# A change to a kernel

A Trainium2 kernel in Tile. Each change is traced through the code before it is run; then its result is given, and at the end why.

## The inputs

From the reference program:

~~~python
kernel_name = 'mk_cond_seq_d2_seqx_r2_9f001e'
~~~

The reference program's inputs, by name, type and shape:

~~~text
x: float32 [8, 512, 512]
cond_1024: float32 [8, 512]
mask_BxSxSx11_ik0: int32 [8, 512, 512, 11]
L0_cond_W_self: float32 [512, 1024]
L0_cond_b_self: float32 [512]
L0_cond_w_bias: float32 [11]
L0_cond_b_bias: float32 []
L0_cond_Wq: float32 [2, 512, 512]
L0_cond_bq: float32 [2, 512]
L0_cond_Wk: float32 [2, 512, 512]
L0_cond_bk: float32 [2, 512]
L0_cond_Wout: float32 [2, 16, 32, 512]
L0_cond_bout: float32 [2, 512]
L1_cond_ln_g: float32 [512]
L1_cond_ln_b: float32 [512]
L1_cond_Wg: float32 [512, 512]
L1_cond_bg: float32 [512]
L1_cond_Wb: float32 [512, 512]
L1_cond_bb: float32 [512]
L1_cond_Wqkv: float32 [1536, 512]
L1_cond_bqkv: float32 [1536]
L1_cond_Wp: float32 [512, 512]
L1_cond_bp: float32 [512]
L1_cond_W1: float32 [2048, 512]
L1_cond_b1: float32 [2048]
L1_cond_W2: float32 [512, 2048]
L1_cond_b2: float32 [512]
~~~

## The kernel

This version passes the check below.

~~~python
import math
from contextlib import ExitStack
import concourse.bass as bass
import concourse.tile as tile
from concourse import mybir
from concourse.masks import make_identity
from concourse._compat import with_exitstack
F32 = mybir.dt.float32
BF16 = mybir.dt.bfloat16
I32 = mybir.dt.int32
AF = mybir.ActivationFunctionType
ALU = mybir.AluOpType
AX = mybir.AxisListType
PSUM = bass.MemoryType.PSUM
DRAM = bass.MemoryType.DRAM
B, N, F = 8, 512, 512
P = 128
C = N // P
H = 16
DH = F // H
HG = H // 4
NG = 20
D2 = 2 * NG
HM = H * D2
KB = HM // P
L = 11
BH = B // 2
MH = BH * NG
BIG = 9000000000000000.0
EPS = 1e-05
COLS = ["bk0", "bk1", "bq0", "bq1", "bg", "bb", "ln_g", "ln_b", "b_q", "b_k"]
ROW_BP, ROW_BV, ROW_BOUT, ROW_SELF = 0, 1, 2, 4
@with_exitstack
def graph_then_self_attention(ctx: ExitStack, tc: tile.TileContext, x, cond_t, adj, w_self_t, wq, wk_t,
                              wout_t, wg_t, wb_t, wqkv_t, wp_t, cols, rows, edge, out):
    nc = tc.nc
    def blocks(ap):
        return ap.rearrange("(c p) f -> p c f", p=P)
    const = ctx.enter_context(tc.tile_pool(name="const", bufs=1))
    dram = ctx.enter_context(tc.tile_pool(name="dram", bufs=1, space=DRAM))
    ident = const.tile([P, P], F32, name="ident")
    make_identity(nc, ident)
    vec = const.tile([P, len(COLS), C], F32, name="vec")
    col = {name: vec[:, i, :] for i, name in enumerate(COLS)}
    edge_bc = const.tile([P, L + 1], F32, name="edge_bc")
    minus_half = const.tile([P, C], F32, name="minus_half")
    nc.vector.memset(minus_half, -0.5)
    gates_t = const.tile([P, 2, C, B], F32, name="gates_t")
    gates = dram.tile([B, 2, F], F32, name="gates")
    mid = dram.tile([B, N, F], F32, name="mid")
    c_d = dram.tile([B, 6, F], BF16, name="c_d")
    q_d = dram.tile([B, 3, HM], BF16, name="q_d")
    vo_d = dram.tile([B, 2, NG, F], F32, name="vo_d")
    with ExitStack() as l0:
        w0 = l0.enter_context(tc.tile_pool(name="w0", bufs=1))
        xp = l0.enter_context(tc.tile_pool(name="xp", bufs=3))
        two = l0.enter_context(tc.tile_pool(name="two", bufs=2))
        three = l0.enter_context(tc.tile_pool(name="three", bufs=3))
        pro = l0.enter_context(tc.tile_pool(name="pro", bufs=1))
        wring = l0.enter_context(tc.tile_pool(name="wring", bufs=4))
        ps = l0.enter_context(tc.tile_pool(name="ps0", bufs=4, space=PSUM))
        ps_p = l0.enter_context(tc.tile_pool(name="ps_p", bufs=2, space=PSUM))
        l0.enter_context(tc.manual_schedule())
        def bank(name):
            return ps.tile([P, 512], F32, tag="bank", name=name)
        def pair(name):
            return ps_p.tile([P, 2, 512], F32, tag="pair", name=name)
        def weight(name, src):
            t = wring.tile([P, C, F], F32, tag="w", name=name)
            nc.sync.dma_start(t, blocks(src))
            return t
        cond_sb = pro.tile([P, C, B], F32, name="cond_sb")
        nc.sync.dma_start(cond_sb, blocks(cond_t))
        x_kv = wring.tile([MH, 2, F], F32, tag="w", name="x_kv")
        for i in range(2):
            for b in range(BH):
                nc.sync.dma_start(x_kv[NG * b:NG * (b + 1), i, :], x[BH * i + b, 0:NG, :])
        wc = weight("wc", w_self_t[F:2 * F, :])
        ws = w0.tile([P, C, F], F32, name="ws")
        nc.sync.dma_start(ws, blocks(w_self_t[0:F, :]))
        nc.sync.dma_start(vec, cols.rearrange("p (k c) -> p k c", c=C))
        nc.sync.dma_start(edge_bc, edge.partition_broadcast(P))
        def room(name):
            return w0.tile([P, 3 * C * HM], F32, tag="kq3", name=name)
        early = room("early")
        cw = early[:B + 1, 0:F]
        nc.sync.dma_start(cw[B:B + 1, :], rows[ROW_SELF:ROW_SELF + 1, :])
        X = {}
        def load_x(b):
            X[b] = xp.tile([P, C, F], F32, tag="x", name=f"x_{b}")
            nc.sync.dma_start(X[b], blocks(x[b]))
        load_x(0)
        A1, WK = {}, {}
        def load_a1(half, c, i):
            a1 = pro.tile([MH, P // 2, L], I32, tag="a1", bufs=3, name=f"a1_{half}_{c}_{i}")
            at = c * P + i * (P // 2)
            for b in range(BH):
                nc.gpsimd.dma_start(a1[NG * b:NG * (b + 1)], adj[BH * half + b, 0:NG, at:at + P // 2, :])
            A1[half, c, i] = a1
        for d in range(2):
            WK[d] = weight(f"wk{d}", wk_t[d])
        ones = const.tile([1, P], F32, name="ones")
        nc.vector.memset(ones, 1.0)
        ones_b = const.tile([3, P], BF16, name="ones_b")
        nc.vector.memset(ones_b, 1.0)
        head = pro.tile([P, 4], F32, name="head")
        nc.vector.memset(head, 0.0)
        for j in range(4):
            nc.vector.memset(head[DH * j:DH * (j + 1), j:j + 1], 1.0)
        def edges(src, parts, n, mask, bias, tag):
            total = pro.tile([P, n], F32, tag=f"{tag}_total", name=f"{tag}_total") if tag == "e1" else \
                two.tile([P, n], F32, tag=f"{tag}_total", bufs=1, name=f"{tag}_total")
            nc.vector.tensor_reduce(total[:parts], src, AX.X, ALU.add)
            nc.vector.tensor_scalar(mask, total[:parts], 0.0, None, ALU.is_gt)
            prod = pro.tile([P, n, L], F32, tag=f"{tag}_prod", name=f"{tag}_prod") if tag == "e1" else \
                two.tile([P, n, L], F32, tag=f"{tag}_prod", bufs=1, name=f"{tag}_prod")
            nc.vector.tensor_tensor(prod[:parts], src, edge_bc[:parts, None, 0:L].to_broadcast([parts, n, L]), ALU.mult)
            nc.vector.tensor_reduce(total[:parts], prod[:parts], AX.X, ALU.add)
            nc.vector.tensor_scalar(bias, total[:parts], edge_bc[:parts, L:L + 1], None, ALU.add)
        mask1 = w0.tile([P, B, C, NG], F32, name="mask1")
        add1 = w0.tile([P, B, C, NG], F32, name="add1")
        def incoming(half, c):
            both = pro.tile([MH, 2, P], F32, tag="both", name=f"both_{half}_{c}")
            for i in range(2):
                load_a1(half, c, i)
            for i in range(2):
                at = slice(i * P // 2, (i + 1) * P // 2)
                edges(A1[half, c, i], MH, P // 2, both[:, 0, at], both[:, 1, at], "e1")
            pt = bank(f"pt_{half}_{c}")
            for i, dst in enumerate((mask1, add1)):
                nc.tensor.transpose(pt[:, i * P:i * P + MH], both[:, i, :], ident[:MH, :MH])
                nc.scalar.copy(dst[:, BH * half:BH * (half + 1), c, :],
                               pt[:, i * P:i * P + MH].rearrange("p (b m) -> p b m", b=BH))
        def three_terms(src, terms, rest):
            left = src
            for i in range(3):
                nc.vector.tensor_copy(terms[:, i], left)
                if i < 2:
                    nc.vector.tensor_tensor(rest, left, terms[:, i], ALU.subtract)
                    left = rest
        pcw = bank("pcw")
        for k in range(C):
            nc.tensor.matmul(pcw[:B, :], cond_sb[:, k, :], wc[:, k, :], start=(k == 0), stop=(k == C - 1))
        nc.scalar.copy(cw[:B, :], pcw[:B, :])
        c_terms = early[:B + 1, 2 * F:2 * F + 3 * F // 2].bitcast(BF16).rearrange("p (i n) -> p i n", i=3)
        three_terms(cw, c_terms, early[:B + 1, F:2 * F])
        for i in range(3):
            nc.sync.dma_start(c_d[:, i, :], c_terms[0:B, i, :])
            for b in range(B):
                nc.sync.dma_start(c_d[b:b + 1, 3 + i, :], c_terms[B:B + 1, i, :])
        c_all = early[:6, 4 * F:8 * F].bitcast(BF16).rearrange("p (b n) -> p b n", b=B)
        nc.sync.dma_start(c_all, c_d.rearrange("b i n -> i b n"))
        def live_rows(src, parts, n, dst, name):
            sums = two.tile([P, n, 1], F32, tag=f"sums{n}", name=f"sums_{name}")
            nc.vector.tensor_reduce(sums[:parts], src, AX.X, ALU.add)
            lt = two.tile([P, n, 6], F32, tag=f"lt{n}", name=f"lt_{name}")
            nc.gpsimd.memset(lt, 1.0)
            nc.vector.tensor_scalar(lt[:parts, :, 0:3], sums[:parts].to_broadcast([parts, n, 3]), 0.0, None, ALU.not_equal)
            pl = bank(f"pl_{name}")
            for c in range(n):
                nc.tensor.transpose(pl[:6, c * parts:(c + 1) * parts], lt[:parts, c, :], ident[:parts, :parts])
            nc.scalar.copy(dst, pl[:6, :n * parts])
        vtk = early[:, 8 * F:8 * F + 2 * C * MH].rearrange("p (c m) -> p c m", c=C)
        for i in range(2):
            pv = bank(f"pvk_{i}")
            for f in range(C):
                nc.tensor.transpose(pv[:, f * MH:(f + 1) * MH], x_kv[:, i, f * P:(f + 1) * P], ident[:MH, :MH])
            (nc.scalar.copy if i else nc.vector.tensor_copy)(
                vtk[:, :, i * MH:(i + 1) * MH], pv[:, :C * MH].rearrange("p (f m) -> p f m", f=C))
        live_kv = pro.tile([6, 2 * MH], BF16, name="live_kv")
        live_rows(x_kv, MH, 2, live_kv, "kv")
        VT, LIVE, SF, CR, QR = {}, {}, {}, {}, {}
        def turn_x(b, f):
            if f == 0:
                VT[b] = two.tile([P, C, N], F32, tag="vt", bufs=1, name=f"vt_{b}")
            pv = bank(f"pv_{b}_{f}")
            for c in range(C):
                nc.tensor.transpose(pv[:, c * P:(c + 1) * P], X[b][:, c, f * P:(f + 1) * P], ident)
            nc.scalar.copy(VT[b][:, f, :], pv)
        def live_of(b):
            CR[b] = two.tile([6, F], BF16, tag="c_row", name=f"c_row_{b}")
            nc.sync.dma_start(CR[b], c_d[b])
            LIVE[b] = two.tile([6, N], BF16, tag="live", name=f"live_{b}")
            live_rows(X[b], P, C, LIVE[b], f"{b}")
        def self_feat(b, f):
            if f == 0:
                SF[b] = two.tile([P, C, N], F32, tag="sf", name=f"sf_{b}")
            psf = bank(f"psf_{b}_{f}")
            cut = slice(f * P, (f + 1) * P)
            for k in range(C):
                nc.tensor.matmul(psf, ws[:, k, cut], VT[b][:, k, :], start=(k == 0), stop=False)
            nc.tensor.matmul(psf, CR[b][:, cut], LIVE[b], start=False, stop=True)
            (nc.scalar.copy if f % 2 else nc.vector.tensor_copy)(SF[b][:, f, :], psf)
        sfk = pro.tile([P, C, 2 * MH], F32, name="sfk")
        psk = [pair(f"psk_{i}") for i in range(2)]
        for f in range(C):
            o = psk[f // 2][:, f % 2, :2 * MH]
            cut = slice(f * P, (f + 1) * P)
            for k in range(C):
                nc.tensor.matmul(o, ws[:, k, cut], vtk[:, k, :], start=(k == 0), stop=False)
        for f in range(C):
            for b in range(B):
                at = slice(b * NG, (b + 1) * NG)
                nc.tensor.matmul(psk[f // 2][:, f % 2, at], c_all[:, b, f * P:(f + 1) * P], live_kv[:, at],
                                 start=False, stop=(b == B - 1))
            if f % 2:
                nc.vector.tensor_copy(sfk[:, f - 1:f + 1, :], psk[f // 2][:, :, :2 * MH])
        live_of(0)
        for f in range(C):
            turn_x(0, f)
        load_x(1)
        for f in range(C):
            self_feat(0, f)
        kt = pro.tile([P, 2, HG, 2 * MH], F32, name="kt")
        later = room("later")
        bout = later[:1, 4 * HM * 2:4 * HM * 2 + 2 * F].rearrange("p (d n) -> p d n", d=2)
        nc.sync.dma_start(bout, rows[ROW_BOUT:ROW_BOUT + 2, :].unsqueeze(0))
        nk = B * HG * D2
        kqb = later[:4, 0:nk]
        for d in range(2):
            for g2 in range(2):
                pk = pair(f"pk_{d}_{g2}")
                for g in (2 * g2, 2 * g2 + 1):
                    o = pk[:, g % 2, :2 * MH]
                    for k in range(C):
                        nc.tensor.matmul(o, WK[d][:, k, g * P:(g + 1) * P], sfk[:, k, :], start=(k == 0), stop=(k == C - 1))
                    nc.vector.tensor_scalar(kt[:, d, g, :], o, col[f"bk{d}"][:, g:g + 1], 1.0 / math.sqrt(DH), ALU.add, ALU.mult)
        for d in range(2):
            bqh = pro.tile([P, HG, 4], F32, tag="bqh", bufs=2, name=f"bqh_{d}")
            for g in range(HG):
                nc.vector.tensor_scalar(bqh[:, g, :], head, col[f"bq{d}"][:, g:g + 1], None, ALU.mult)
            pb = pair(f"pb_{d}")
            for g in range(HG):
                nc.tensor.matmul(pb[:4, g // 2, (g % 2) * 2 * MH:(g % 2 + 1) * 2 * MH], bqh[:, g, :], kt[:, d, g, :],
                                 start=True, stop=True)
            for g in range(HG):
                nc.scalar.copy(kqb.rearrange("p (b g e) -> p b g e", b=B, g=HG)[:, :, g, d * NG:(d + 1) * NG],
                               pb[:4, g // 2, (g % 2) * 2 * MH:(g % 2 + 1) * 2 * MH].rearrange("p (b m) -> p b m", b=B))
        q_terms = later[:4, 2 * nk:2 * nk + 3 * nk // 2].bitcast(BF16).rearrange("p (i n) -> p i n", i=3)
        three_terms(kqb, q_terms, later[:4, nk:2 * nk])
        for i in range(3):
            for j in range(4):
                nc.sync.dma_start(q_d[:, i].rearrange("b (g j e) -> b g j e", g=HG, j=4)[:, :, j, :].unsqueeze(0),
                                  q_terms[j:j + 1, i, :].rearrange("p (b g e) -> p b g e", b=B, g=HG))
        KQ = {}
        def keys(half):
            wq_sb = [weight(f"wq{d}_{half}", wq[d]) for d in range(2)]
            most = room(f"kq3_{half}").rearrange("p (b f e) -> p b f e", b=3, f=C)
            last = two.tile([P, C, HM], F32, tag="kq1", name=f"kq1_{half}")
            for i in range(3):
                KQ[BH * half + i] = most[:, i]
            KQ[BH * half + 3] = last
            n = 0
            for f in range(C):
                for d in range(2):
                    pq = [pair(f"pq_{half}_{f}_{d}_{i}") for i in range(2)]
                    for g in range(HG):
                        for j in range(4):
                            on = slice(DH * j, DH * (j + 1))
                            nc.tensor.matmul(pq[j // 2][:, j % 2, g * MH:(g + 1) * MH], wq_sb[d][on, g, f * P:(f + 1) * P],
                                             kt[on, d, g, half * MH:(half + 1) * MH], start=True, stop=True)
                    for j in range(4):
                        src = pq[j // 2][:, j % 2, :HG * MH].rearrange("p (g b m) -> p g b m", g=HG, b=BH)
                        n += 1
                        copy = nc.scalar.copy if n % 2 else nc.vector.tensor_copy
                        copy(most[:, :, f, :].rearrange("p b (g j e) -> p g j b e", g=HG, j=4)[:, :, j, :, d * NG:(d + 1) * NG],
                             src[:, :, 0:3, :])
                        copy(last[:, f, :].rearrange("p (g j e) -> p g j e", g=HG, j=4)[:, :, j, d * NG:(d + 1) * NG],
                             src[:, :, 3, :])
        vo = w0.tile([P, 2, KB, P], F32, name="vo")
        nc.gpsimd.memset(vo, 0.0)
        WO = {}
        def out_weights(d, half):
            if half == 0:
                WO[d] = weight(f"wo{d}", wout_t[d])
            pw = bank(f"pw_{d}_{half}")
            for k in range(C):
                nc.tensor.matmul(pw[:MH, :], sfk[:, k, half * MH:(half + 1) * MH], WO[d][:, k, :], start=(k == 0), stop=False)
            nc.tensor.matmul(pw[:MH, :], ones[:, :MH], bout[:, d, :], start=False, stop=True)
            vot = pro.tile([MH, F], F32, tag="vot", bufs=2, name=f"vot_{d}_{half}")
            nc.scalar.copy(vot, pw[:MH, :])
            for b in range(BH):
                nc.sync.dma_start(vo_d[BH * half + b, d], vot[NG * b:NG * (b + 1), :])
        def load_vo(b):
            src = vo_d[b].rearrange("d m f -> (d m) f")
            for h in range(H):
                r, end = h * D2, (h + 1) * D2
                while r < end:
                    i = r // P
                    to = min(end, (i + 1) * P)
                    at = DH * h - 96 * i
                    nc.sync.dma_start(vo[r - i * P:to - i * P, b % 2, i, at:at + DH],
                                      src[r - h * D2:to - h * D2, DH * h:DH * (h + 1)])
                    r = to
        MASK, ADD = {}, {}
        def outgoing(b):
            QR[b] = two.tile([3, HM], BF16, tag="q_row", name=f"q_row_{b}")
            nc.sync.dma_start(QR[b], q_d[b])
            m0 = two.tile([P, C, NG], F32, tag="m0", bufs=1, name=f"m0_{b}")
            s0 = two.tile([P, C, NG], F32, tag="s0", bufs=1, name=f"s0_{b}")
            for i in range(2):
                on = slice(2 * i, 2 * i + 2)
                a0 = two.tile([P, 2, NG * L], I32, tag="a0", name=f"a0_{b}_{i}")
                nc.gpsimd.dma_start(a0, adj[b, i * N // 2:(i + 1) * N // 2, 0:NG, :].rearrange("(c p) m l -> p c (m l)", p=P))
                edges(a0.rearrange("p c (m l) -> p (c m) l", l=L), P, 2 * NG,
                      m0[:, on].rearrange("p c m -> p (c m)"), s0[:, on].rearrange("p c m -> p (c m)"), "e0")
            MASK[b] = two.tile([P, C, 2, NG], F32, tag="mask", name=f"mask_{b}")
            ADD[b] = two.tile([P, C, 2, NG], F32, tag="add", name=f"add_{b}")
            for d, (m, s) in enumerate(((m0, s0), (mask1[:, b], add1[:, b]))):
                nc.gpsimd.tensor_copy(MASK[b][:, :, d, :], m)
                far = two.tile([P, C, NG], F32, tag="far", bufs=1, name=f"far_{b}_{d}")
                nc.gpsimd.tensor_scalar(far, m, 1.0, BIG, ALU.subtract, ALU.mult)
                nc.gpsimd.tensor_tensor(ADD[b][:, :, d, :], s, far, ALU.add)
        T, WT = {}, {}
        def scores0(b, c):
            cut = slice(c * P, (c + 1) * P)
            pss = pair(f"pss_{b}_{c}")
            for i in range(2):
                on = slice(i * HM // 2, (i + 1) * HM // 2)
                o = pss[:, i, :HM // 2]
                for k in range(C):
                    nc.tensor.matmul(o, SF[b][:, k, cut], KQ[b][:, k, on], start=(k == 0), stop=False)
                nc.tensor.matmul(o, ones_b, QR[b][:, on], start=False, stop=True)
            t = three.tile([P, H, D2], F32, tag="t", name=f"t_{b}_{c}")
            nh = H // 2
            for i in range(2):
                nc.vector.tensor_tensor(t[:, i * nh:(i + 1) * nh], pss[:, i, :HM // 2].rearrange("p (h e) -> p h e", h=nh),
                                        MASK[b][:, c, None].rearrange("p o d m -> p o (d m)").to_broadcast([P, nh, D2]), ALU.mult)
            nc.gpsimd.tensor_tensor(t, t, ADD[b][:, c, None].rearrange("p o d m -> p o (d m)").to_broadcast([P, H, D2]), ALU.add)
            T[b, c] = t
        def softmax0(b, c):
            t = T[b, c]
            tv = t.rearrange("p h (d m) -> p (h d) m", d=2)
            top = three.tile([P, 2 * H, 1], F32, tag="top", name=f"top_{b}_{c}")
            nc.vector.tensor_reduce(top, tv, AX.X, ALU.max)
            nc.gpsimd.tensor_tensor(tv, tv, top.to_broadcast([P, 2 * H, NG]), ALU.subtract)
            nc.scalar.activation(tv, tv, AF.Exp)
            den = three.tile([P, 2 * H, 1], F32, tag="den", name=f"den_{b}_{c}")
            nc.vector.tensor_reduce(den, tv, AX.X, ALU.add)
            nc.vector.reciprocal(den, den)
            nc.gpsimd.tensor_tensor(tv, tv, den.to_broadcast([P, 2 * H, NG]), ALU.mult)
        def turn_weights(b, c):
            flat = T[b, c].rearrange("p h e -> p (h e)")
            pt = pair(f"ptw_{b}_{c}").rearrange("p a n -> p (a n)")
            for i in range(KB):
                nc.tensor.transpose(pt[:, i * P:(i + 1) * P], flat[:, i * P:(i + 1) * P], ident)
            wt = two.tile([P, KB, P], F32, tag="wt", name=f"wt_{b}_{c}")
            nc.scalar.copy(wt, pt[:, :KB * P].rearrange("p (i n) -> p i n", i=KB))
            WT[b, c] = wt
        def result0(b, c):
            cut = slice(c * P, (c + 1) * P)
            po = bank(f"po_{b}_{c}")
            for g in range(HG):
                nc.tensor.matmul(po[:, g * P:(g + 1) * P], SF[b][:, g, cut], ident, is_transpose=True, start=(g == 0), stop=False)
            for i in range(KB):
                nc.tensor.matmul(po[:, 96 * i:96 * i + P], WT[b, c][:, i, :], vo[:, b % 2, i, :], start=False, stop=(i == KB - 1))
            nc.vector.scalar_tensor_tensor(X[b][:, c, :], po, 0.0, X[b][:, c, :], ALU.max, ALU.add)
            nc.scalar.dma_start(mid[b, c * P:(c + 1) * P, :], X[b][:, c, :])
        def gate_vectors():
            pg = bank("pg")
            for i, (src, name) in enumerate(((wg_t, "wg"), (wb_t, "wb"))):
                w = weight(name, src)
                for f in range(C):
                    at = (i * C + f) * B
                    for k in range(C):
                        nc.tensor.matmul(pg[:, at:at + B], w[:, k, f * P:(f + 1) * P], cond_sb[:, k, :],
                                         start=(k == 0), stop=(k == C - 1))
            gb = pro.tile([P, 2, C, B], F32, name="gb")
            for i, name in enumerate(("bg", "bb")):
                nc.vector.tensor_tensor(gb[:, i], pg[:, i * C * B:(i + 1) * C * B].rearrange("p (c b) -> p c b", b=B),
                                        col[name].unsqueeze(2).to_broadcast([P, C, B]), ALU.add)
            for i, name in enumerate(("ln_g", "ln_b")):
                nc.vector.tensor_tensor(gates_t[:, i], gb[:, 0], col[name].unsqueeze(2).to_broadcast([P, C, B]), ALU.mult)
            nc.vector.tensor_tensor(gates_t[:, 1], gates_t[:, 1], gb[:, 1], ALU.add)
            for i in range(2):
                pr = bank(f"pr_{i}")
                for f in range(C):
                    nc.tensor.transpose(pr[:B, f * P:(f + 1) * P], gates_t[:, i, f, :], ident)
                gate_rows = pro.tile([B, F], F32, tag="vot", bufs=2, name=f"gate_rows_{i}")
                nc.scalar.copy(gate_rows, pr[:B, :])
                nc.sync.dma_start(gates[:, i, :], gate_rows)
        for c in range(C):
            incoming(0, c)
        for d in range(2):
            for half in range(2):
                out_weights(d, half)
        keys(0)
        load_vo(0)
        outgoing(0)
        live_of(1)
        for f in range(C):
            turn_x(1, f)
        load_x(2)
        slots = [(b, c) for b in range(B) for c in range(C)]
        scores0(*slots[0])
        softmax0(*slots[0])
        scores0(*slots[1])
        for n, (b, c) in enumerate(slots):
            if n + 1 < len(slots):
                softmax0(*slots[n + 1])
            if n + 2 < len(slots):
                scores0(*slots[n + 2])
            turn_weights(b, c)
            if c < 2 and b + 1 < B:
                for f in (2 * c, 2 * c + 1):
                    self_feat(b + 1, f)
            if c >= 2 and b + 2 < B:
                for f in (2 * (c - 2), 2 * (c - 2) + 1):
                    turn_x(b + 2, f)
            result0(b, c)
            if c == 0 and b + 1 < B:
                outgoing(b + 1)
            if c == 1:
                if b + 1 < B:
                    load_vo(b + 1)
                if b + 2 < B:
                    live_of(b + 2)
            if c == C - 1 and b + 3 < B:
                load_x(b + 3)
            if b < 2 and c >= 2:
                incoming(1, 2 * b + c - 2)
            if b == 2 and c == 0:
                gate_vectors()
            if b == 3 and c == 1:
                keys(1)
    att_scale = 1.0 / math.sqrt(F)
    w1 = ctx.enter_context(tc.tile_pool(name="w1", bufs=1, reuse_waits="tile"))
    xq = ctx.enter_context(tc.tile_pool(name="xq", bufs=3, reuse_waits="tile"))
    zh = ctx.enter_context(tc.tile_pool(name="zh", bufs=1, reuse_waits="tile"))
    qkp = ctx.enter_context(tc.tile_pool(name="qkp", bufs=10, reuse_waits="tile"))
    vp = ctx.enter_context(tc.tile_pool(name="vp", bufs=2, reuse_waits="tile"))
    aop = ctx.enter_context(tc.tile_pool(name="aop", bufs=6, reuse_waits="tile"))
    gp = ctx.enter_context(tc.tile_pool(name="gp", bufs=1, reuse_waits="tile"))
    op = ctx.enter_context(tc.tile_pool(name="op", bufs=2, reuse_waits="tile"))
    ep = ctx.enter_context(tc.tile_pool(name="ep", bufs=8, reuse_waits="tile"))
    tp = ctx.enter_context(tc.tile_pool(name="tp", bufs=5, reuse_waits="tile"))
    small = ctx.enter_context(tc.tile_pool(name="small", bufs=4, reuse_waits="tile"))
    ps_s = ctx.enter_context(tc.tile_pool(name="ps_s1", bufs=2, space=PSUM))
    ps_g = ctx.enter_context(tc.tile_pool(name="ps_g1", bufs=3, space=PSUM))
    ps_a = ctx.enter_context(tc.tile_pool(name="ps_a1", bufs=1, space=PSUM))
    def bank(name):
        return ps_g.tile([P, 512], F32, tag="bank", name=name)
    wqkv = [w1.tile([P, C, F], F32, tag=f"wqkv{i}", name=f"wqkv{i}") for i in range(3)]
    for i in range(3):
        nc.sync.dma_start(wqkv[i], blocks(wqkv_t[i]))
    wp = w1.tile([P, C, F], F32, name="wp")
    nc.sync.dma_start(wp, blocks(wp_t))
    row_bc = w1.tile([P, 2, F], F32, name="row_bc")
    nc.sync.dma_start(row_bc, rows[0:2, :].partition_broadcast(P))
    def statistics(src, n, name):
        mv = small.tile([P, n, 2], F32, tag=f"mv{n}", name=f"mv_{name}")
        for i in range(n):
            st = small.tile([P, 6], F32, tag="st", name=f"st_{name}_{i}")
            nc.vector.bn_stats(st, src[:, i, :])
            nc.vector.bn_aggr(mv[:, i, :], st)
        rstd = small.tile([P, n], F32, tag=f"rstd{n}", name=f"rstd_{name}")
        nc.vector.tensor_scalar(rstd, mv[:, :, 1], EPS, None, ALU.add)
        nc.gpsimd.tensor_tensor(rstd, rstd, minus_half[:, :n], ALU.pow)
        return mv, rstd
    X, Z, HT, Q, K, V, AO, GATE = {}, {}, {}, {}, {}, {}, {}, {}
    def fetch(b):
        X[b] = xq.tile([P, C, F], F32, tag="xq", name=f"xq_{b}")
        nc.sync.dma_start(X[b], blocks(mid[b]))
    def norm(b):
        mv, rstd = statistics(X[b], C, f"{b}")
        Z[b] = zh.tile([P, C, F], F32, tag="z", name=f"z_{b}")
        for c in range(C):
            nc.vector.tensor_scalar(Z[b][:, c, :], X[b][:, c, :], mv[:, c, 0:1], rstd[:, c:c + 1], ALU.subtract, ALU.mult)
        nc.gpsimd.tensor_tensor(X[b], X[b], row_bc[:, ROW_BP:ROW_BP + 1, :].to_broadcast([P, C, F]), ALU.add)
    def turn(b, f):
        if f == 0:
            HT[b] = zh.tile([P, C, N], F32, tag="ht", name=f"ht_{b}")
        pz = bank(f"pz_{b}_{f}")
        for c in range(C):
            nc.tensor.transpose(pz[:, c * P:(c + 1) * P], Z[b][:, c, f * P:(f + 1) * P], ident)
        nc.scalar.activation(HT[b][:, f, :], pz, AF.Identity, bias=gates_t[:, 1, f, b:b + 1], scale=gates_t[:, 0, f, b:b + 1])
    class Group:
        def __init__(self, name, stationary, moving, after):
            self.name, self.stationary, self.moving, self.after = name, stationary, moving, after
        def half(self, n):
            if n == 0:
                self.out = bank(self.name)
            for k in (2 * n, 2 * n + 1):
                nc.tensor.matmul(self.out, self.stationary(k), self.moving(k), start=(k == 0), stop=(k == C - 1))
            if n == 1:
                self.after(self.out)
    def q_or_k(b, i, f):
        def after(out):
            dst = qkp.tile([P, N], F32, tag="qk", name=f"{'qk'[i]}_{b}_{f}")
            nc.scalar.activation(dst, out, AF.Identity, bias=col["b_q" if i == 0 else "b_k"][:, f:f + 1])
            (Q, K)[i][b, f] = dst
        return Group(f"pqk_{b}_{i}_{f}", lambda k: wqkv[i][:, k, f * P:(f + 1) * P], lambda k: HT[b][:, k, :], after)
    def value(b, c):
        def after(out):
            if c == 0:
                V[b] = vp.tile([P, C, F], F32, tag="v", name=f"v_{b}")
            nc.vector.tensor_tensor(V[b][:, c, :], out, row_bc[:, ROW_BV, :], ALU.add)
        return Group(f"pv1_{b}_{c}", lambda k: HT[b][:, k, c * P:(c + 1) * P], lambda k: wqkv[2][:, k, :], after)
    def project(b, c):
        def after(out):
            if c == 0:
                GATE[b] = gp.tile([P, 2, F], F32, tag="gate", name=f"gate_{b}")
                nc.sync.dma_start(GATE[b], gates[b].partition_broadcast(P))
            gate = GATE[b]
            h1 = X[b][:, c, :]
            nc.vector.tensor_tensor(h1, out, h1, ALU.add)
            mv1, rstd1 = statistics(X[b][:, c:c + 1, :], 1, f"{b}_{c}")
            o = op.tile([P, F], F32, tag="o", name=f"o_{b}_{c}")
            nc.vector.scalar_tensor_tensor(o, h1, mv1[:, 0, 0:1], gate[:, 0, :], ALU.subtract, ALU.mult)
            nc.vector.scalar_tensor_tensor(o, o, rstd1[:, 0:1], h1, ALU.mult, ALU.add)
            nc.gpsimd.tensor_tensor(o, o, gate[:, 1, :], ALU.add)
            nc.sync.dma_start(out_rows(b, c), o)
        return Group(f"ppj_{b}_{c}", lambda k: AO[b, k][:, c * P:(c + 1) * P], lambda k: wp[:, k, :], after)
    def out_rows(b, c):
        return out[b, c * P:(c + 1) * P, :]
    steps = [(b, g, c) for b in range(B) for g in range(HG) for c in range(C)]
    S, E, ET, DEN, PAO = {}, {}, {}, {}, {}
    def scores(n):
        b, g, c = steps[n]
        S[n] = [ps_s.tile([P, 2, N], F32, tag="s", name=f"s_{n}_{pair}") for pair in range(2)]
        for j in range(4):
            on = slice(DH * j, DH * (j + 1))
            nc.tensor.matmul(S[n][j // 2][:, j % 2, :], Q[b, g][on, c * P:(c + 1) * P], K[b, g][on, :], start=True, stop=True)
    TOP = {}
    def tops(n):
        TOP[n] = small.tile([P, 4], F32, tag="top", name=f"top_{n}")
        DEN[n] = small.tile([P, 4], F32, tag="den", name=f"den_{n}")
        for pair in range(2):
            nc.vector.tensor_reduce(TOP[n][:, 2 * pair:2 * pair + 2], S[n][pair], AX.X, ALU.max, negate=True)
    def exps(n):
        E[n] = []
        for j in range(4):
            e = ep.tile([P, N], F32, tag="e", name=f"e_{n}_{j}")
            nc.scalar.activation(e, S[n][j // 2][:, j % 2, :], AF.Exp, bias=TOP[n][:, j:j + 1], accum_out=DEN[n][:, j:j + 1])
            E[n].append(e)
    def normalize(n, pair):
        at = slice(2 * pair, 2 * pair + 2)
        nc.vector.reciprocal(DEN[n][:, at], DEN[n][:, at])
        for j in (2 * pair, 2 * pair + 1):
            nc.gpsimd.tensor_scalar(E[n][j], E[n][j], DEN[n][:, j:j + 1], att_scale, ALU.mult, ALU.mult)
    def turn_probs(n, j):
        pt = bank(f"pt1_{n}_{j}")
        for k in range(C):
            nc.tensor.transpose(pt[:, k * P:(k + 1) * P], E[n][j][:, k * P:(k + 1) * P], ident)
        return pt
    def take_probs(n, j, pt):
        et = tp.tile([P, C, P], F32, tag="et", name=f"et_{n}_{j}")
        if j < 2:
            nc.scalar.copy(et, pt.rearrange("p (k n) -> p k n", k=C))
        else:
            nc.vector.tensor_copy(et, pt.rearrange("p (k n) -> p k n", k=C))
        ET[n, j] = et
    def weigh(n):
        b, g, c = steps[n]
        if c == 0:
            PAO[b, g] = ps_a.tile([P, 512], F32, tag="pao", name=f"pao_{b}_{g}")
        for k in range(C):
            for j in range(4):
                h = 4 * g + j
                nc.tensor.matmul(PAO[b, g][DH * j:DH * (j + 1), c * P:(c + 1) * P], V[b][:, k, DH * h:DH * (h + 1)],
                                 ET[n, j][:, k, :], start=(k == 0), stop=(k == C - 1))
        if c == C - 1:
            AO[b, g] = aop.tile([P, N], F32, tag="ao", name=f"ao_{b}_{g}")
            nc.scalar.copy(AO[b, g], PAO[b, g])
    def work(b):
        first = [project(b - 1, c) for c in range(C)] if b > 0 else []
        then = []
        if b + 1 < B:
            then = [q_or_k(b + 1, 0, 0), q_or_k(b + 1, 1, 0)] + [value(b + 1, c) for c in range(C)]
            then += [q_or_k(b + 1, i, f) for f in range(1, C) for i in range(2)]
        return first, then
    with tc.manual_schedule():
        fetch(0)
        fetch(1)
        norm(0)
        for f in range(C):
            turn(0, f)
        for group in [q_or_k(0, 0, 0), q_or_k(0, 1, 0)] + [value(0, c) for c in range(C)] \
                + [q_or_k(0, i, 1) for i in range(2)]:
            group.half(0)
            group.half(1)
        left = [q_or_k(0, i, f) for f in range(2, C) for i in range(2)]
        scores(0)
        tops(0)
        exps(0)
        for pair in range(2):
            normalize(0, pair)
        for n, (b, g, c) in enumerate(steps):
            at = n % 16
            if at == 0:
                first, then = work(b)
                if b == 0:
                    first = left
            group = first[at] if at < len(first) else None
            if at >= 4 and 16 - at <= len(then):
                group = then[len(then) - (16 - at)]
            more = n + 1 < len(steps)
            if more:
                scores(n + 1)
                tops(n + 1)
            pts = [turn_probs(n, 0), turn_probs(n, 1)]
            take_probs(n, 0, pts[0])
            take_probs(n, 1, pts[1])
            if more:
                exps(n + 1)
            if group:
                group.half(0)
            pts = [turn_probs(n, 2), turn_probs(n, 3)]
            take_probs(n, 2, pts[0])
            if more:
                normalize(n + 1, 0)
            take_probs(n, 3, pts[1])
            if more:
                normalize(n + 1, 1)
            if group:
                group.half(1)
            weigh(n)
            if at == 8 and b + 2 < B:
                fetch(b + 2)
            if at == 0 and b + 1 < B:
                norm(b + 1)
            if at in (2, 3) and b + 1 < B:
                for f in {2: range(0, 2), 3: range(2, C)}[at] if b > 0 else {2: (), 3: range(C)}[at]:
                    turn(b + 1, f)
        for c in range(C):
            group = project(B - 1, c)
            group.half(0)
            group.half(1)
def kernel(**inputs):
    import numpy as np
    import concourse.bacc as bacc
    from concourse.bass_utils import run_bass_kernel_spmd
    a = {k: np.asarray(v) for k, v in inputs.items()}
    def columns(v):
        return v.reshape(C, P).T
    bqkv = a["L1_cond_bqkv"].reshape(F, 3)
    vectors = {
        "bg": a["L1_cond_bg"], "bb": a["L1_cond_bb"],
        "ln_g": a["L1_cond_ln_g"], "ln_b": a["L1_cond_ln_b"], "b_q": bqkv[:, 0], "b_k": bqkv[:, 1],
    }
    for d in range(2):
        vectors[f"bk{d}"] = a["L0_cond_bk"][d]
        vectors[f"bq{d}"] = a["L0_cond_bq"][d]
    arrays = {
        "x": a["x"],
        "cond_t": a["cond_1024"].T,
        "adj": a["mask_BxSxSx11_ik0"],
        "w_self_t": a["L0_cond_W_self"].T,
        "wq": a["L0_cond_Wq"],
        "wk_t": a["L0_cond_Wk"].transpose(0, 2, 1),
        "wout_t": a["L0_cond_Wout"].reshape(2, F, F).transpose(0, 2, 1),
        "wg_t": a["L1_cond_Wg"].T,
        "wb_t": a["L1_cond_Wb"].T,
        "wqkv_t": a["L1_cond_Wqkv"].reshape(F, 3, F).transpose(1, 2, 0),
        "wp_t": a["L1_cond_Wp"].T,
        "cols": np.concatenate([columns(vectors[name]) for name in COLS], axis=1),
        "rows": np.concatenate([a["L1_cond_bp"][None], bqkv[:, 2][None], a["L0_cond_bout"], a["L0_cond_b_self"][None]], axis=0),
        "edge": np.concatenate([a["L0_cond_w_bias"], a["L0_cond_b_bias"].reshape(1)]),
    }
    nc = bacc.Bacc("TRN2", target_bir_lowering=False, num_devices=1)
    given, args = {}, []
    for name, v in arrays.items():
        v = np.ascontiguousarray(v)
        given[f"in_{name}"] = v
        args.append(nc.dram_tensor(f"in_{name}", v.shape, mybir.dt.from_np(v.dtype), kind="ExternalInput").ap())
    args.append(nc.dram_tensor("out", (B, N, F), F32, kind="ExternalOutput").ap())
    with tile.TileContext(nc) as tc:
        graph_then_self_attention(tc, *args)
    r = run_bass_kernel_spmd(nc, [given], core_ids=[0])
    return r.results[0]["out"]
~~~

## The check

Each version is built for the chip and then run in the instruction-level simulator with its race detector on. The run must end, and the outputs must be finite and agree with the reference within bounds. A version can fail by a data race, a semaphore race, a deadlock, NaN or inf, wrong values, a read of memory that it has not written, or a refusal by the build. The simulator fills memory that was never written with NaN and refuses most reads of bytes that still belong to an earlier tile. Tile gives a tile its slot at its first write; tiles of one tag take their slots in the order in which the code first writes them, while other ready work may be reordered; a deadlock over slots is found when the kernel is built.

## Change 1, to the kernel above

~~~diff
--- before.py
+++ after.py
@@ -92,13 +92,19 @@
         load_x(0)
         A1, WK = {}, {}
         def load_a1(half, c, i):
-            a1 = pro.tile([MH, P // 2, L], I32, tag="a1", bufs=3, name=f"a1_{half}_{c}_{i}")
+            a1 = pro.tile([MH, P // 2, L], I32, tag="a1", bufs=4, name=f"a1_{half}_{c}_{i}")
             at = c * P + i * (P // 2)
             for b in range(BH):
                 nc.gpsimd.dma_start(a1[NG * b:NG * (b + 1)], adj[BH * half + b, 0:NG, at:at + P // 2, :])
             A1[half, c, i] = a1
         for d in range(2):
             WK[d] = weight(f"wk{d}", wk_t[d])
+        WQ = {(d, 0): weight(f"wq{d}_0", wq[d]) for d in range(2)}
+        WO = {d: weight(f"wo{d}", wout_t[d]) for d in range(2)}
+        for b in (1, 2):
+            load_x(b)
+        for n in range(C):
+            load_a1(0, n // 2, n % 2)
         ones = const.tile([1, P], F32, name="ones")
         nc.vector.memset(ones, 1.0)
         ones_b = const.tile([3, P], BF16, name="ones_b")
@@ -119,13 +125,14 @@
             nc.vector.tensor_scalar(bias, total[:parts], edge_bc[:parts, L:L + 1], None, ALU.add)
         mask1 = w0.tile([P, B, C, NG], F32, name="mask1")
         add1 = w0.tile([P, B, C, NG], F32, name="add1")
-        def incoming(half, c):
-            both = pro.tile([MH, 2, P], F32, tag="both", name=f"both_{half}_{c}")
-            for i in range(2):
-                load_a1(half, c, i)
+        BOTH = {}
+        def incoming_edges(half, c):
+            both = BOTH[half, c] = pro.tile([MH, 2, P], F32, tag="both", bufs=2, name=f"both_{half}_{c}")
             for i in range(2):
                 at = slice(i * P // 2, (i + 1) * P // 2)
                 edges(A1[half, c, i], MH, P // 2, both[:, 0, at], both[:, 1, at], "e1")
+        def incoming(half, c):
+            both = BOTH[half, c]
             pt = bank(f"pt_{half}_{c}")
             for i, dst in enumerate((mask1, add1)):
                 nc.tensor.transpose(pt[:, i * P:i * P + MH], both[:, i, :], ident[:MH, :MH])
@@ -144,18 +151,21 @@
         nc.scalar.copy(cw[:B, :], pcw[:B, :])
         c_terms = early[:B + 1, 2 * F:2 * F + 3 * F // 2].bitcast(BF16).rearrange("p (i n) -> p i n", i=3)
         three_terms(cw, c_terms, early[:B + 1, F:2 * F])
-        for i in range(3):
-            nc.sync.dma_start(c_d[:, i, :], c_terms[0:B, i, :])
-            for b in range(B):
-                nc.sync.dma_start(c_d[b:b + 1, 3 + i, :], c_terms[B:B + 1, i, :])
+        nc.scalar.dma_start(c_d[:, 0:3, :], c_terms[0:B])
+        nc.scalar.dma_start(c_d[:, 3:6, :].rearrange("b i n -> b (i n)").unsqueeze(0),
+                            c_terms[B:B + 1].rearrange("p i n -> p (i n)").unsqueeze(1).to_broadcast([1, B, 3 * F]))
         c_all = early[:6, 4 * F:8 * F].bitcast(BF16).rearrange("p (b n) -> p b n", b=B)
-        nc.sync.dma_start(c_all, c_d.rearrange("b i n -> i b n"))
-        def live_rows(src, parts, n, dst, name):
+        nc.scalar.dma_start(c_all, c_d.rearrange("b i n -> i b n"))
+        LT = {}
+        def live_sums(src, parts, n, name):
             sums = two.tile([P, n, 1], F32, tag=f"sums{n}", name=f"sums_{name}")
             nc.vector.tensor_reduce(sums[:parts], src, AX.X, ALU.add)
             lt = two.tile([P, n, 6], F32, tag=f"lt{n}", name=f"lt_{name}")
             nc.gpsimd.memset(lt, 1.0)
             nc.vector.tensor_scalar(lt[:parts, :, 0:3], sums[:parts].to_broadcast([parts, n, 3]), 0.0, None, ALU.not_equal)
+            LT[name] = lt
+        def live_rows(parts, n, dst, name):
+            lt = LT[name]
             pl = bank(f"pl_{name}")
             for c in range(n):
                 nc.tensor.transpose(pl[:6, c * parts:(c + 1) * parts], lt[:parts, c, :], ident[:parts, :parts])
@@ -168,7 +178,6 @@
             (nc.scalar.copy if i else nc.vector.tensor_copy)(
                 vtk[:, :, i * MH:(i + 1) * MH], pv[:, :C * MH].rearrange("p (f m) -> p f m", f=C))
         live_kv = pro.tile([6, 2 * MH], BF16, name="live_kv")
-        live_rows(x_kv, MH, 2, live_kv, "kv")
         VT, LIVE, SF, CR, QR = {}, {}, {}, {}, {}
         def turn_x(b, f):
             if f == 0:
@@ -181,7 +190,7 @@
             CR[b] = two.tile([6, F], BF16, tag="c_row", name=f"c_row_{b}")
             nc.sync.dma_start(CR[b], c_d[b])
             LIVE[b] = two.tile([6, N], BF16, tag="live", name=f"live_{b}")
-            live_rows(X[b], P, C, LIVE[b], f"{b}")
+            live_rows(P, C, LIVE[b], f"{b}")
         def self_feat(b, f):
             if f == 0:
                 SF[b] = two.tile([P, C, N], F32, tag="sf", name=f"sf_{b}")
@@ -191,6 +200,8 @@
                 nc.tensor.matmul(psf, ws[:, k, cut], VT[b][:, k, :], start=(k == 0), stop=False)
             nc.tensor.matmul(psf, CR[b][:, cut], LIVE[b], start=False, stop=True)
             (nc.scalar.copy if f % 2 else nc.vector.tensor_copy)(SF[b][:, f, :], psf)
+        live_sums(x_kv, MH, 2, "kv")
+        live_sums(X[0], P, C, "0")
         sfk = pro.tile([P, C, 2 * MH], F32, name="sfk")
         psk = [pair(f"psk_{i}") for i in range(2)]
         for f in range(C):
@@ -199,18 +210,17 @@
             for k in range(C):
                 nc.tensor.matmul(o, ws[:, k, cut], vtk[:, k, :], start=(k == 0), stop=False)
         for f in range(C):
+            turn_x(0, f)
+        live_rows(MH, 2, live_kv, "kv")
+        live_of(0)
+        incoming_edges(0, 0)
+        for f in range(C):
             for b in range(B):
                 at = slice(b * NG, (b + 1) * NG)
                 nc.tensor.matmul(psk[f // 2][:, f % 2, at], c_all[:, b, f * P:(f + 1) * P], live_kv[:, at],
                                  start=False, stop=(b == B - 1))
             if f % 2:
-                nc.vector.tensor_copy(sfk[:, f - 1:f + 1, :], psk[f // 2][:, :, :2 * MH])
-        live_of(0)
-        for f in range(C):
-            turn_x(0, f)
-        load_x(1)
-        for f in range(C):
-            self_feat(0, f)
+                nc.scalar.copy(sfk[:, f - 1:f + 1, :], psk[f // 2][:, :, :2 * MH])
         kt = pro.tile([P, 2, HG, 2 * MH], F32, name="kt")
         later = room("later")
         bout = later[:1, 4 * HM * 2:4 * HM * 2 + 2 * F].rearrange("p (d n) -> p d n", d=2)
@@ -233,18 +243,21 @@
             for g in range(HG):
                 nc.tensor.matmul(pb[:4, g // 2, (g % 2) * 2 * MH:(g % 2 + 1) * 2 * MH], bqh[:, g, :], kt[:, d, g, :],
                                  start=True, stop=True)
+            self_feat(0, 2 * d)
             for g in range(HG):
                 nc.scalar.copy(kqb.rearrange("p (b g e) -> p b g e", b=B, g=HG)[:, :, g, d * NG:(d + 1) * NG],
                                pb[:4, g // 2, (g % 2) * 2 * MH:(g % 2 + 1) * 2 * MH].rearrange("p (b m) -> p b m", b=B))
         q_terms = later[:4, 2 * nk:2 * nk + 3 * nk // 2].bitcast(BF16).rearrange("p (i n) -> p i n", i=3)
         three_terms(kqb, q_terms, later[:4, nk:2 * nk])
+        for f in (1, 3):
+            self_feat(0, f)
         for i in range(3):
             for j in range(4):
-                nc.sync.dma_start(q_d[:, i].rearrange("b (g j e) -> b g j e", g=HG, j=4)[:, :, j, :].unsqueeze(0),
+                nc.scalar.dma_start(q_d[:, i].rearrange("b (g j e) -> b g j e", g=HG, j=4)[:, :, j, :].unsqueeze(0),
                                   q_terms[j:j + 1, i, :].rearrange("p (b g e) -> p b g e", b=B, g=HG))
         KQ = {}
         def keys(half):
-            wq_sb = [weight(f"wq{d}_{half}", wq[d]) for d in range(2)]
+            wq_sb = [WQ[d, half] for d in range(2)]
             most = room(f"kq3_{half}").rearrange("p (b f e) -> p b f e", b=3, f=C)
             last = two.tile([P, C, HM], F32, tag="kq1", name=f"kq1_{half}")
             for i in range(3):
@@ -269,10 +282,7 @@
                              src[:, :, 3, :])
         vo = w0.tile([P, 2, KB, P], F32, name="vo")
         nc.gpsimd.memset(vo, 0.0)
-        WO = {}
         def out_weights(d, half):
-            if half == 0:
-                WO[d] = weight(f"wo{d}", wout_t[d])
             pw = bank(f"pw_{d}_{half}")
             for k in range(C):
                 nc.tensor.matmul(pw[:MH, :], sfk[:, k, half * MH:(half + 1) * MH], WO[d][:, k, :], start=(k == 0), stop=False)
@@ -280,7 +290,7 @@
             vot = pro.tile([MH, F], F32, tag="vot", bufs=2, name=f"vot_{d}_{half}")
             nc.scalar.copy(vot, pw[:MH, :])
             for b in range(BH):
-                nc.sync.dma_start(vo_d[BH * half + b, d], vot[NG * b:NG * (b + 1), :])
+                nc.scalar.dma_start(vo_d[BH * half + b, d], vot[NG * b:NG * (b + 1), :])
         def load_vo(b):
             src = vo_d[b].rearrange("d m f -> (d m) f")
             for h in range(H):
@@ -379,18 +389,25 @@
                 gate_rows = pro.tile([B, F], F32, tag="vot", bufs=2, name=f"gate_rows_{i}")
                 nc.scalar.copy(gate_rows, pr[:B, :])
                 nc.sync.dma_start(gates[:, i, :], gate_rows)
-        for c in range(C):
+        incoming_edges(0, 1)
+        for n in range(C, 2 * C):
+            load_a1(0, n // 2, n % 2)
+        keys(0)
+        for f in range(C):
+            turn_x(1, f)
+        for c in (0, 1):
             incoming(0, c)
+        for c in (2, 3):
+            incoming_edges(0, c)
         for d in range(2):
             for half in range(2):
                 out_weights(d, half)
-        keys(0)
+        live_sums(X[1], P, C, "1")
+        for c in (2, 3):
+            incoming(0, c)
         load_vo(0)
         outgoing(0)
         live_of(1)
-        for f in range(C):
-            turn_x(1, f)
-        load_x(2)
         slots = [(b, c) for b in range(B) for c in range(C)]
         scores0(*slots[0])
         softmax0(*slots[0])
@@ -407,6 +424,8 @@
             if c >= 2 and b + 2 < B:
                 for f in (2 * (c - 2), 2 * (c - 2) + 1):
                     turn_x(b + 2, f)
+                if c == 2:
+                    live_of(b + 2)
             result0(b, c)
             if c == 0 and b + 1 < B:
                 outgoing(b + 1)
@@ -414,13 +433,20 @@
                 if b + 1 < B:
                     load_vo(b + 1)
                 if b + 2 < B:
-                    live_of(b + 2)
+                    live_sums(X[b + 2], P, C, f"{b + 2}")
             if c == C - 1 and b + 3 < B:
                 load_x(b + 3)
-            if b < 2 and c >= 2:
-                incoming(1, 2 * b + c - 2)
+            if b < 2:
+                if c % 2 == 0:
+                    for i in range(2):
+                        load_a1(1, 2 * b + c // 2, i)
+                else:
+                    incoming_edges(1, 2 * b + c // 2)
+            if 1 <= b <= 2 and c % 2 == 0:
+                incoming(1, 2 * (b - 1) + c // 2)
             if b == 2 and c == 0:
                 gate_vectors()
+                WQ.update({(d, 1): weight(f"wq{d}_1", wq[d]) for d in range(2)})
             if b == 3 and c == 1:
                 keys(1)
     att_scale = 1.0 / math.sqrt(F)
~~~

### Trace

1. The diff in order:
   - `a1` ring goes from 3 to 4 slots.
   - Early `weight` calls for WQ and WO go on the sync queue (tag "w", 4 slots), then `load_x(1)`, `load_x(2)` (tag "x", 3 slots) and four `load_a1`.
   - `incoming` is split, with `both` at 2 slots.
   - The `c_d` and `c_all` DMAs move to the scalar queue; one uses a broadcast source.
   - `live_rows` is split into `live_sums` and `live_rows` (tags `lt2`, `lt4`).
   - `turn_x(0)` moves between the two `psk` matmul loops; the `sfk` copy moves to ScalarE.
   - `self_feat(0, ·)` moves among the `pb` work.
   - `q_d` and `vo_d` stores move to the scalar queue.
   - `keys(0)` moves ahead of `out_weights`.
   - In the main loop, `live_of`, `load_a1`, `incoming_edges`, `incoming` and the half-1 WQ loads are re-placed.

2. Space. Growth is 2816 B for `a1` (64·11·4) and 1024 B for `both`. Bytes per partition, small tiles rounded to 32:
   - const 1792
   - w0: 8192+30720+2560+2560+5120 = 49152
   - xp 24576
   - two 66240
   - three 8448
   - pro: 128+11264+32+256+2816+2048+320+2560+5120+128+4096+256 = 29024
   - wring 32768

   The sum is 212000, against about 208 KiB, the usable figure in the Trainium skill's SBUF page. It fits by about 800 B on the printed tiles. PSUM stays at 4 + 2·2 = 8 banks.

3. The early weights. First-write order in tag "w" is x_kv, wc, wk0, wk1, wq0_0, wq1_0, wo0, wo1. Does the sync queue stall for ever on wq0_0, which needs the slot of x_kv or of wc? Readers of x_kv are the `pvk` transposes and `live_sums(x_kv, …)`, which need nothing later on sync. wq0_0 and wq1_0 take the slots of x_kv and of wc, read by `pcw`. wo0 and wo1 follow wk0 and wk1, read by the `pk` matmuls. Those need `sfk`, hence `c_all`, and `c_all` is now on the scalar queue. CR[0] sits behind wo1 on sync, but only `self_feat(0, ·)` needs it, and its first call comes after all `pk`. No cycle here.

4. The `c_d` broadcast. The destination `c_d[:, 3:6, :]` becomes [1, 8, 1536]; the source is partition 8 with a zero middle step, also [1, 8, 1536], bf16 on both sides. Each destination element is named once and only the source repeats, which is legal. The read into `c_all` is a tracked dependency on both writes. Closed.

5. `lt4` and `live`. `LT["0"]` is written before `live_of(0)`, and `LT["1"]` before `live_of(1)`. In the loop `live_sums(X[b + 2], …)` runs at c = 1 and `live_of(b + 2)` at c = 2. Every key is written before it is read.

6. `both` and `a1`. The first four `a1` tiles fill four slots; the next four follow edges(0,0) and edges(0,1). In the loop b = 0 loads and computes c-blocks 0 and 1; at b = 1, `incoming(1,0)` at c = 0 precedes `incoming_edges(1,2)` at c = 1. The last, `incoming(1,3)`, falls at b = 2, c = 2, before `outgoing(4)` at b = 3, c = 0. Two `both` slots suffice.

7. `keys(0)` before `out_weights`. Which tiles share "kq3"? `room` uses `tag="kq3"` in `w0` with bufs=1: early, later, kq3_0, then kq3_1. So the first write of kq3_0 needs every access of `later` finished. What reads `later`? `kqb`, `q_terms`, the scratch `later[:4, nk:2 * nk]` of `three_terms`, and also `bout = later[:1, 4 * HM * 2:4 * HM * 2 + 2 * F]`. `bout` is read in `out_weights`: `nc.tensor.matmul(pw[:MH, :], ones[:, :MH], bout[:, d, :], start=False, stop=True)`. The diff leaves both lines alone and gives `bout` no other tile.

8. Is that read now behind the write? Before the change all four `out_weights` calls preceded `keys(0)`. Now the order is `keys(0)`, `turn_x(1, f)`, incoming, then `out_weights`. Running `keys(0)` by hand:
   - f = 0, d = 0 takes `pq` pairs 0 and 1 and issues 16 matmuls.
   - Its first copy, n = 1, is `nc.scalar.copy` into `most`, the first write of kq3_0. It waits for `later` to be released.
   - f = 0, d = 1 asks for two more pairs. `ps_p` has bufs=2, both held by pairs whose copies have not run, so TensorE waits there.
   - The `bout` matmuls lie after these on TensorE.
   
   The cycle is: the ScalarE copy waits for `later`, `later` waits for the `bout` matmuls, those stand behind the d = 1 `pq` matmuls, and those wait for the copies.

9. Could ready work be reordered out of it? The block is under `tc.manual_schedule()`, which points to the written order on each engine; its implementation is not printed. The author's removal of the `c_d` stores from the sync queue is consistent with queues kept in that order. On ScalarE `nc.scalar.copy(vot, pw[:MH, :])` is behind the stuck copy. Only a scheduler that lifted `out_weights` over `keys(0)` on TensorE would escape.

10. The remaining uses of "kq3" and "w". `wq0_1` and `wq1_1` at b = 2 follow wg and wb in the ring, and take the slots of wo0 and wo1, whose readers are earlier. `keys(1)` at b = 3, c = 1 comes after `scores0(2, 3)` and before `scores0(4, 0)`. Both close. `VT` with one slot also closes: `turn_x(1, 0)` follows `self_feat(0, 3)`.

11. Weighing. Steps 2 to 6 and 10 give no failure, though the space margin is thin. Steps 7 and 8 give a cycle over the single kq3 slot that depends on no timing, only on per-engine program order. It would be met while slots are allotted at build, ahead of any numeric result. The forecast is a deadlock.

Verdict before the run: it deadlocks (chance of passing: 8 in 100).

### Result

The version deadlocked.

~~~text
DeadlockException: Deadlock detected!
Tile pq_0_0_1_0_499 (needed by I-501, InstMatmult from kernel.py::273) is waiting for a slot of tag 'pair' of pool 'ps_p' (bufs=2); all of that tag's slots are held by pq_0_0_0_0_473, pq_0_0_0_1_474.
Tile kq3_0_471 (needed by I-491, InstTensorCopy from kernel.py::279) is waiting for a slot of tag 'kq3' of pool 'w0' (bufs=1); all of that tag's slots are held by later_314.
If the tiles on a line above must be live at the same time, raise bufs= for their tag or give some of them another tag.
  line 693, in kernel: with tile.TileContext(nc) as tc:
~~~

## Trying a fix

Steps 7 and 8 found this fault. `kq3_0_471` at line 279 waits for `later_314`, which `bout` keeps alive until `out_weights`; `pq_0_0_1_0_499` at line 273 waits for the two held `pair` slots. `bout` needs memory outside "kq3": 4096 B exceed step 2's margin, but "kq1" has an idle slot.

~~~diff
--- before.py
+++ after.py
@@ -224,5 +224,5 @@
         kt = pro.tile([P, 2, HG, 2 * MH], F32, name="kt")
         later = room("later")
-        bout = later[:1, 4 * HM * 2:4 * HM * 2 + 2 * F].rearrange("p (d n) -> p d n", d=2)
+        bout = two.tile([1, 2, F], F32, tag="kq1", name="bout")
         nc.sync.dma_start(bout, rows[ROW_BOUT:ROW_BOUT + 2, :].unsqueeze(0))
         nk = B * HG * D2
~~~

`later` then holds only `kqb`, `q_terms` and scratch, all used before `keys(0)`, so `kq3_0` can start. Tag "kq1" has two slots of 10240 B: `bout` and `kq1_0` fill them, and `kq1_1` follows the last `bout` matmul. The space total stays at 212000 B. The order of `keys(0)` ahead of `out_weights` is kept. The remaining risk is a race or a wrong value in the moved DMAs, which the deadlock would have hidden. Chance of passing: 83 in 100.

The patched version passed the check.

The run confirms that giving `bout` its own "kq1" tile removes the cycle, and that no second fault lay behind it for this check; the patched version was not run on a chip. The patch cures the fault. It keeps `keys(0)` ahead of `out_weights` and gives up no part of the change; `kq1_1` now follows the last read of `bout` in its slot, which the written order already supplies.

## Why change 1 failed

With bufs=1, the first write of a tile waits for the last access to any view of the tile that held the slot before. The rule comes from the shared `tag="kq3"` in `room` and from the message, which names the holder; that `bout` is the view still to be read follows from the code. Before the change, the loop over `out_weights` ran before `keys(0)`, so `later` had its last read first.

On a chip. The build stops while the instructions are being ordered, so no program exists and nothing reaches a chip.

The trace in hindsight. Steps 7 and 8 decided it, and both hold. The space total of step 2 recounts to 212000 bytes, and the patch leaves it unchanged.

Step 9 rested partly on a guess from moved DMA stores about how the scheduler orders queues; its code is not printed. The first result settles that `out_weights` was not lifted over `keys(0)`. It did not settle every closing of steps 2 to 6 and 10, since the build stopped first. The patched version, which keeps the lines those steps judge apart from the place of `bout`, passed the check and bears out that none of them hides a failure.

To carry over. When the first write of a tile is moved earlier, or a read of the tile that held its slot before is moved later, list every view cut from that earlier tile, such as `bout` inside `later`. Check that each view's last reader can run without waiting for that write, directly or behind other work on its engine, or give the view a tile under another tag.
